# A change to a kernel

A Trainium2 kernel in raw Bass. Each change is traced through the code before it is run; then its result is given, and at the end why.

## The inputs

From the reference program:

~~~python
kernel_name = 'mk_gnn_preln_d1_gnn_r8_5a9f36'
_drawn_inputs = setup_inputs
def setup_inputs(seed: int=0):
    np.random.seed(seed)
    _w = jnp.asarray
    def _rec_inputs():
        import jax
        import jax.numpy as jnp
        _gk = jax.random.key(seed)
        x = -0.000202 + 1 * jax.random.normal(jax.random.fold_in(_gk, 1), (6250, 64), jnp.float32)
        src = jax.random.randint(jax.random.fold_in(_gk, 2), (200000,), 0, 6250, jnp.int32)
        dst = jax.random.randint(jax.random.fold_in(_gk, 3), (200000,), 0, 6250, jnp.int32)
        _o = jnp.argsort(dst, stable=True)
        src = src[_o]
        dst = dst[_o]
        return (x, src, dst)
    x, src, dst = _rec_inputs()
    def _L0_gnn_setup():
        import jax, jax.numpy as jnp
        import numpy as np
        N_NODES = 12500
        N_EDGES = 200000
        D = 64
        def _ngcf_conv(x, W1, W2, src, dst, n_nodes):
            ones = jnp.ones(src.shape[0], dtype=x.dtype)
            deg_out = jnp.clip(jax.ops.segment_sum(ones, src, num_segments=n_nodes), 1.0)
            deg_in = jnp.clip(jax.ops.segment_sum(ones, dst, num_segments=n_nodes), 1.0)
            norm = jax.lax.rsqrt(deg_out[src] * deg_in[dst])
            h_src = x[src]
            h_dst = x[dst]
            msg = (h_src @ W1 + h_src * h_dst @ W2) * norm[:, None]
            agg = jax.ops.segment_sum(msg, dst, num_segments=n_nodes)
            return x @ W1 + agg
        key = jax.random.key(seed)
        ks = jax.random.split(key, 8)
        s = 1.0 / np.sqrt(D)
        return {'x': jax.random.normal(ks[0], (N_NODES, D), dtype=jnp.float32), 'edge_src': jax.random.randint(ks[1], (N_EDGES,), 0, N_NODES, dtype=jnp.int32), 'edge_dst': jax.random.randint(ks[2], (N_EDGES,), 0, N_NODES, dtype=jnp.int32), 'W1_1': jax.random.normal(ks[3], (D, D), dtype=jnp.float32) * s, 'W2_1': jax.random.normal(ks[4], (D, D), dtype=jnp.float32) * s, 'W1_2': jax.random.normal(ks[5], (D, D), dtype=jnp.float32) * s, 'W2_2': jax.random.normal(ks[6], (D, D), dtype=jnp.float32) * s}
    _L0_gnn_all = _L0_gnn_setup()
    _L0_gnn_in = {k: v for k, v in _L0_gnn_all.items() if k in ('W1_1', 'W2_1', 'W1_2', 'W2_2')}
    del _L0_gnn_all
    return {'x': x, 'src': src, 'dst': dst, 'L0_gnn_W1_1': _L0_gnn_in['W1_1'], 'L0_gnn_W2_1': _L0_gnn_in['W2_1'], 'L0_gnn_W1_2': _L0_gnn_in['W1_2'], 'L0_gnn_W2_2': _L0_gnn_in['W2_2']}
def setup_inputs(seed=0):
    import zlib
    import numpy as np
    out = dict(_drawn_inputs(seed))
    spreads = {}
    factors = {}
    for name, (base, spread) in spreads.items():
        noise = np.random.default_rng([zlib.crc32(name.encode()), seed]).standard_normal(out[name].shape)
        drawn = base * np.exp(spread * noise) if base else spread * noise
        out[name] = jnp.asarray(drawn.astype(out[name].dtype))
    for name, factor in factors.items():
        out[name] = (out[name] * factor).astype(out[name].dtype)
    return out
~~~

## The kernel

This version passes the check below. Parts that the changes do not touch are left out, as marked.

~~~python
from contextlib import ExitStack
import concourse.bass as bass
from concourse import mybir
from concourse.alu_op_type import AluOpType as ALU
FP32 = mybir.dt.float32
BF16 = mybir.dt.bfloat16
FP16 = mybir.dt.float16
FP8 = mybir.dt.float8e4
FP8E5 = mybir.dt.float8e5
I32 = mybir.dt.int32
U32 = mybir.dt.uint32
I16 = mybir.dt.int16
# ... lines 13 to 15 left out
NODES, D, EDGES = 6250, 64, 200000
P, Q = 125, 50
BLOCKS = 49
WORDS = 16
PERWORD = 8
GROUPS = BLOCKS * WORDS
TILES, ROWS = 7, 112
PER_TILE = BLOCKS // TILES
SPAN = 384
# ... lines 25 to 28 left out
SROWS = EDGES // ROWLEN
SAMPLES = ROWLEN // GRAIN
LASTBEGIN = (EDGES - SPAN) // GRAIN
LOS_RING = 3
HOT_RING = 4
SAVED_RING = 2
EARLY_TILES = 4
EPS = 1e-5
UNIT = 2.0 ** -9
EDGE_UNIT = 2.0 ** -13
BOTH = 1.0 + 0x3C / 1024.0
MAGIC = 2.0 ** 23
SC0 = 2.0 ** 12
PITCH = 130
PIECE = 7
HALF = 8 * (Q - 1)
COLS = HALF + Q - 1
UNITS = 2 * BLOCKS
USTEPS = BSTEPS // 2
UPT = 2 * PER_TILE
KEYLEN = GROUPS * STEPS * 2
STACKLEN = 2 * PER_TILE * SPAN
# ... lines 51 to 57 stand in the diff
    def __init__(self, eng, sem):
        self.eng, self.sem, self.n = eng, sem, 0
    def __call__(self, ins):
        self.n += 1
        ins.then_inc(self.sem, 1)
        self.eng.wait_ge(self.sem, self.n)
def wait_alone(eng, sem, value, tally):
    eng.wait_ge(sem, value)
    eng.sem_inc(tally, 1)
def node_rows(dram, s, b0, b1):
    rows = 32
    if b1 == BLOCKS and b0 == BLOCKS - 1:
        rows = len(range(128 * b0 + s, NODES, 4))
    return bass.AP(dram.tensor, dram.offset + (128 * b0 + s) * D, [[4 * D, rows], [128 * D, b1 - b0], [1, D]]), rows
def gnn(nc, x, src, dst, w1_1, w2_1, w1_2, w2_2, out):
    weights = (w1_1, w2_1, w1_2, w2_2)
    with ExitStack() as ctx:
        flag = ctx.enter_context(nc.sbuf_tensor("flag", [1, 1], I32))
        with ExitStack() as c:
            fast_path(nc, c, x, src, dst, weights, out, flag)
        ok = nc.values_load(flag[0:1, 0:1], min_val=0, max_val=1)
        with nc.If(ok == 0):
            with ExitStack() as c:
                general_path(nc, general_start(nc, c, x, src, dst, weights, out))
def fast_path(nc, c, x, src, dst, weights, out, flag):
    def sb(name, shape, dt):
        return c.enter_context(nc.sbuf_tensor(name, shape, dt))
    def ps(name, shape, dt=FP32):
        return c.enter_context(nc.psum_tensor(name, shape, dt))
    def sem(name):
        return c.enter_context(nc.semaphore(name))
    stab = nc.dram_tensor("samples", [SROWS, SAMPLES], I32, kind="Internal").ap()
    rtab = nc.dram_tensor("rows_table", [ROWS, 3, SPAN], FP16, kind="Internal").ap()
# ... lines 91 to 96 left out
    late = sb("late", [128, BLOCKS * PITCH], FP16)
    los = sb("los", [128, LOS_RING, BSTEPS, 128], BF16)
    hots = sb("hots", [128, HOT_RING, USTEPS, Q - 1], FP16)
    saved = sb("saved", [128, SAVED_RING, 2, COLS], FP32)
    mixed = sb("mixed", [128, KEYLEN + STACKLEN], BF16)
    work = sb("work", [128, 4 * SPAN], I32)
    p_rows = sb("p_rows_sb", [ROWS, SPAN], BF16)
    q_rows = sb("q_rows", [ROWS, SPAN], FP16)
    rows = sb("rows", [ROWS, 3, SPAN], FP16)
    select = sb("select", [96, WORDS * (Q - 1)], FP16)
# ... lines 107 to 112 left out
    last = sb("last", [SROWS, 1], FP32)
    row_f = sb("row_f", [ROWS, TILES], FP32)
    row_i = sb("row_i", [ROWS, TILES], U32)
    group0 = sb("group0", [ROWS, TILES], FP32)
    offset = sb("offset", [ROWS, TILES], FP32)
    before = sb("before", [ROWS, TILES], FP32)
    begin = sb("begin", [ROWS, TILES], FP32)
    begin_i = sb("begin_i", [ROWS, TILES], U32)
    ident = sb("ident", [128, 128], FP32)
    identb = sb("identb", [128, 128], BF16)
    iota_p = sb("iota_p", [128, 128], BF16)
    onesb = sb("onesb", [128, 1], BF16)
    ones = sb("ones", [128, 1], FP32)
    wt = sb("wt", [128, 2, D], FP32)
    eps = sb("eps", [128, 1], FP32)
    stats = sb("stats", [128, BLOCKS, 6], FP32)
    spread = sb("spread", [128, 2, BLOCKS], FP32)
    neg_mean = sb("neg_mean", [128, BLOCKS], FP32)
    var = sb("var", [128, BLOCKS], FP32)
    std = sb("std", [128, BLOCKS], FP32)
    rstd = sb("rstd", [128, BLOCKS], FP32)
    bound = sb("bound", [128, 1], FP32)
# ... lines 135 to 148 stand in the diff
    fine = []
    for t in range(TILES):
        at = t * 4 * SPAN if t < EARLY_TILES else (BLOCKS - 9 + 2 * (t - EARLY_TILES)) * Q * WORDS
        home = late if t < EARLY_TILES else flat_words
        fine.append(home[0:ROWS, at:at + 4 * SPAN].bitcast(I32).rearrange("p (k e) -> p k e", k=2))
    parts1 = late[:].rearrange("p (q c) -> p q c", c=PITCH)
    los_flat = los[:].rearrange("p a s c -> p (a s c)")
    los_1, los_2 = los_flat[:, BSTEPS * 128:2 * BSTEPS * 128], los_flat[:, 2 * BSTEPS * 128:]
    dst_i = los_2[0:SROWS, 0:2 * ROWLEN].bitcast(I32)
    later = los_2[0:SROWS, 2 * ROWLEN:2 * ROWLEN + GROUPS]
    first = los_2[0:SROWS, 2 * ROWLEN + GROUPS:2 * ROWLEN + 3 * GROUPS].bitcast(FP32)
    window = los_1[0:ROWS, 0:2 * TILES * SAMPLES].bitcast(I32).rearrange("p (t e) -> p t e", t=TILES)
    samples = los_1[0:SROWS, 2 * TILES * SAMPLES:2 * (TILES + 1) * SAMPLES].bitcast(I32)
    junk = los_1[0:ROWS, 2 * (TILES + 1) * SAMPLES:(3 * TILES + 2) * SAMPLES].rearrange("p (t e) -> p t e", t=TILES)
    words_late = flat_words[:, (BLOCKS - 3) * Q * WORDS:].bitcast(FP32)
    wabs = words_late[:, 448:512]
    norms = words_late[:, 512:640]
    of_v = words_late[0:96, 640:640 + 3 * (Q - 1)].rearrange("p (k v) -> p k v", k=3)
    parts0 = los_flat[:, 0:BLOCKS * PITCH].bitcast(FP16).rearrange("p (q c) -> p q c", c=PITCH)
    scaled = los_flat[:, 128 * 64:128 * 64 + 2 * BLOCKS * D].bitcast(FP32).rearrange("p (q f) -> p q f", f=D)
    keys = mixed[:, 0:KEYLEN].rearrange("p (s t) -> p s t", t=2)
    stack = mixed[:, KEYLEN:KEYLEN + STACKLEN].bitcast(FP16).rearrange("p (a j e) -> p a j e", a=2, j=PER_TILE)
    tiles = mixed[:, 0:Q * 128].bitcast(FP8).rearrange("p (a q c) -> p a q c", a=2, c=128)
    tile_words = mixed[:, 0:Q * 128].bitcast(I32).rearrange("p (a q c) -> p a q c", a=2, c=32)
    q_i = work[0:ROWS, 0:SPAN]
    p_i = work[0:ROWS, SPAN:2 * SPAN]
    place = work[0:ROWS, 2 * SPAN:3 * SPAN].bitcast(FP32)
    work_f = work[:].bitcast(FP32)
    s_hi = [work_f[:, i * D:(i + 1) * D] for i in range(2)]
# ... lines 178 to 183 stand in the diff
    turn_t = ps("turn_t", [128, 512])
    iota_bank = ps("iota_bank", [128, 512])
    bound_ps = turn_t[:, 3 * 128:3 * 128 + D]
    row_ps = diff[1][:, 1, 0:TILES]
    iota_pairs = iota_bank[:, 0:64]
    iota_ps = iota_pairs.bitcast(BF16)
    acc = [diff[0][:, i] for i in range(2)]
    turn_z = [diff[1][:, i] for i in range(2)]
    t_ps = [turn_t, slab[0]]
    sum_ps = slab[1]
    dst_in = sem("dst_in")
    consts = sem("consts")
    samples_ready = sem("samples_ready")
    samples_out = sem("samples_out")
    w_in = sem("w_in")
    x_zeroed = sem("x_zeroed")
    x_in = sem("x_in")
    later_ready = sem("later_ready")
    rows_counted = sem("rows_counted")
    row_ready = sem("row_ready")
    window_in = [sem(f"window_in{i}") for i in range(2)]
    begin_ready = sem("begin_ready")
# ... lines 206 to 213 left out
    stack_in = sem("stack_in")
    select_ready = sem("select_ready")
    diff_ready = sem("diff_ready")
    weights_ready = sem("weights_ready")
    words_copied = sem("words_copied")
    hist_added = sem("hist_added")
    turned = sem("turned")
    keys_ready = sem("keys_ready")
    los_ready = sem("los_ready")
    slab_ready = sem("slab_ready")
    slab_saved = sem("slab_saved")
    dve_steps = sem("dve_steps")
    act_steps = sem("act_steps")
    wabs_ready = sem("wabs_ready")
    bound_ready = sem("bound_ready")
    bound_read = sem("bound_read")
    var_ready = sem("var_ready")
    std_ready = sem("std_ready")
    rstd_ready = sem("rstd_ready")
    pool_steps = sem("pool_steps")
    stats_ready = sem("stats_ready")
    normed = sem("normed")
# ... lines 236 to 241 stand in the diff
    tile_ready = sem("tile_ready")
    acc_ready = sem("acc_ready")
    hi_saved = sem("hi_saved")
    s_ready = sem("s_ready")
    clip_ready = sem("clip_ready")
# ... lines 247 to 253 stand in the diff
    hi1_ready = sem("hi1_ready")
    parts1_ready = sem("parts1_ready")
    totals_ready = sem("totals_ready")
    totals_summed = sem("totals_summed")
    y_ready = sem("y_ready")
    y_out = sem("y_out")
    POSITIONS = 2 * BLOCKS
    BEGIN = {t: UPT * (t - 1) - 8 for t in range(2, TILES)}
    DECODE = {u0 + after: (t, step) for t, u0 in BEGIN.items() for step, after in enumerate((0, 1, 2, 8, 9))}
    WEIGH_BESIDE = {u0 // 2 + 5: t for t, u0 in BEGIN.items()}
    TURN_AFTER = {3: 1, **{u0 + 9: t for t, u0 in BEGIN.items()}}
    KEYS_AFTER = {4: 1, **{u0 + 10: t for t, u0 in BEGIN.items()}}
    FETCH_AFTER = {u0 - 6 + 2 * k: (t, k) for t, u0 in BEGIN.items() for k in range(2)}
    FIRST_SCALE, BOUND, SECOND_SCALE = 5, 12, 8
    STATS, PER_BLOCK = 11, 5
    MOMENTS = {38: 0, 39: 1, 40: 2}
    STD_AFTER, STD_BESIDE = 42, 25
    APPLY = 51
    NORM = {APPLY + 3 * i: (i % 2, i // 2) for i in range(2 * (BLOCKS // PIECE))}
    STORES = ((0, 16), (16, 32), (32, 42), (42, 48), (48, 49))
    def slots(m):
        return [((2 * m + i) // STEPS, (2 * m + i) % STEPS) for i in range(2)]
# ... lines 276 to 280 left out
    with nc.Block() as block:
        @block.sync
        def _(sp):
            def load_x():
                sp.wait_ge(x_zeroed, 1)
                for s in range(4):
                    for b0, b1 in ((0, BLOCKS - 1), (BLOCKS - 1, BLOCKS)):
                        part, n = node_rows(x, s, b0, b1)
                        sp.dma_start(x_sb[32 * s:32 * s + n, b0:b1], part).then_inc(x_in, 16)
# ... lines 290 to 294 left out
            for layer in range(2):
                for k in range(2):
                    sp.dma_start(wt[k * D:(k + 1) * D, layer], weights[2 * layer + k]).then_inc(w_in, 16)
# ... lines 298 to 313 left out
            for b0, b1 in STORES:
                sp.wait_ge(y_ready, b1)
                for s in range(4):
                    part, n = node_rows(out, s, b0, b1)
                    sp.dma_start(part, x_sb[32 * s:32 * s + n, b0:b1]).then_inc(y_out, 16)
# ... lines 319 to 321 left out
        def _(pool):
# ... lines 323 to 378 left out
            def moments(n):
                mean_e, mean_o = stats[:, :, 1], stats[:, :, 4]
                if n == 0:
                    pool.wait_ge(stats_ready, BLOCKS)
                    p(nc.gpsimd.tensor_tensor(out=neg_mean[:], in0=mean_e, in1=mean_o, op=ALU.add))
                    p(nc.gpsimd.tensor_tensor(out=spread[:, 0], in0=mean_e, in1=mean_o, op=ALU.subtract))
                elif n == 1:
                    p(nc.gpsimd.tensor_scalar(neg_mean[:], neg_mean[:], -0.5, 0.0, ALU.mult, ALU.add))
                    p(nc.gpsimd.tensor_tensor(out=spread[:, 0], in0=spread[:, 0], in1=spread[:, 0], op=ALU.mult))
                else:
                    p(nc.gpsimd.tensor_tensor(out=spread[:, 1], in0=stats[:, :, 2], in1=stats[:, :, 5], op=ALU.add))
                    p(nc.gpsimd.tensor_scalar(spread[:, 0], spread[:, 0], D / 4.0, 0.0, ALU.mult, ALU.add))
                    nc.gpsimd.tensor_tensor(out=var[:], in0=spread[:, 0], in1=spread[:, 1],
# ... lines 392 to 408 left out
                                    base=0, pattern=[[-1, 128]], channel_multiplier=1).then_inc(consts, 1)
            nc.gpsimd.memset(eps[:], EPS).then_inc(consts, 1)
            pool.wait_ge(consts, 12)
            nc.gpsimd.memset(norms[0:D], 165.0).then_inc(consts, 1)
            pool.wait_ge(consts, 13)
            nc.gpsimd.memset(norms[D:128], 1254.0).then_inc(consts, 1)
            pool.wait_ge(consts, 14)
            nc.gpsimd.memset(x_sb[:, BLOCKS - 1:BLOCKS], 0.0).then_inc(x_zeroed, 1)
            pool.wait_ge(begin_ready, 2)
            for k in range(2):
                fetch(1, k)
            for u in range(UNITS):
                if u % 2 == 1:
                    keep_words(u // 2)
                if u in FETCH_AFTER:
                    fetch(*FETCH_AFTER[u])
                if u in DECODE:
                    decode(*DECODE[u])
                if u in MOMENTS:
                    moments(MOMENTS[u])
                if u == APPLY:
# ... lines 430 to 435 stand in the diff
            nc.vector.memset(stack[0:96], 0.0).then_inc(stack_zeroed, 1)
            nc.vector.memset(onesb[:], 1.0)
            v(nc.vector.memset(ones[:], 1.0))
            dve.wait_ge(consts, 8)
            v(nc.vector.tensor_copy(iota_pairs, iota_p[:].bitcast(FP32)))
            v(nc.vector.tensor_scalar(part_i[:], part_i[:], 31, None, ALU.bitwise_and))
            v(nc.vector.tensor_copy(part_f[:], part_i[:]))
            v(nc.vector.tensor_scalar(mask[:], word_no[:], part_f[:, 0:1], None, ALU.is_equal))
            v(nc.vector.tensor_tensor(out=of_v[0:32, 0], in0=of_v[0:32, 1], in1=of_v[0:32, 1], op=ALU.mult))
            v(nc.vector.tensor_scalar(of_v[0:32, 2], of_v[0:32, 0], -1.0, 1.0, ALU.mult, ALU.add))
            v(nc.vector.tensor_scalar(of_v[32:64, 2], of_v[32:64, 1], 2.0, None, ALU.mult))
            v(nc.vector.memset(of_v[64:96, 2], -1.0))
            nc.vector.tensor_tensor(out=select[:].rearrange("p (w v) -> p w v", w=WORDS),
                                    in0=of_v[:, 2].unsqueeze(1).to_broadcast([96, WORDS, Q - 1]),
                                    in1=mask[:].unsqueeze(2).to_broadcast([96, WORDS, Q - 1]),
                                    op=ALU.mult).then_inc(select_ready, 1)
            dve.wait_ge(dst_in, 32)
            nc.vector.tensor_copy(samples, dst_i[:, GRAIN - 1:ROWLEN:GRAIN]).then_inc(samples_ready, 1)
            v(nc.vector.tensor_copy(last[:], dst_i[:, ROWLEN - 1:ROWLEN]))
            nc.vector.tensor_scalar(later, first, last[:, 0:1], None, ALU.is_gt).then_inc(later_ready, 1)
            v(nc.vector.tensor_scalar(offset[:], group0[:], -1.0, 1.0, ALU.mult, ALU.add))
# ... lines 457 to 494 left out
                key = keys[:, steps, :].unsqueeze(2).to_broadcast([128, BSTEPS, 64, 2])
                val = (iota_ps.rearrange("e (v t) -> e v t", t=2).unsqueeze(1)
                       .to_broadcast([128, BSTEPS, 64, 2]))
                nc.vector.tensor_tensor(out=los[:, b % LOS_RING].rearrange("e s (v t) -> e s v t", t=2),
                                        in0=key, in1=val, op=ALU.is_equal).then_inc(los_ready, 1)
            def norm_stats(b):
                if b == STATS:
                    dve.wait_ge(x_in, 16 * 8)
                for q in range(PER_BLOCK * (b - STATS), min(PER_BLOCK * (b - STATS + 1), BLOCKS)):
                    if q >= 0:
                        nc.vector.bn_stats(stats[:, q], x_sb[:, q]).then_inc(stats_ready, 1)
            def first_scale():
                dve.wait_ge(w_in, 64)
                nc.vector.scalar_tensor_tensor(wabs, wt[:, 0], -1.0, wt[:, 0], ALU.mult, ALU.max).then_inc(wabs_ready, 1)
            def second_scale():
                dve.wait_ge(bound_ready, 1)
                nc.vector.tensor_reduce(out=bound[:], in_=bound_ps, axis=AX.X, op=ALU.max).then_inc(bound_read, 1)
                dve.wait_ge(bound_read, 1)
                v(nc.vector.tensor_scalar(bound[:], bound[:], 2.0 ** -60, None, ALU.max))
                v(nc.vector.tensor_scalar(power[:].bitcast(I32), bound[:].bitcast(I32), 0x7F800000, None,
                                          ALU.bitwise_and))
                v(nc.vector.tensor_scalar(scale1[:].bitcast(I32), power[:].bitcast(I32), -1.0, float(254 << 23),
# ... lines 517 to 535 stand in the diff
                low_hots(b)
                if b == 0:
                    find_begin(1, TILES)
                if b == 2:
                    decode_early(1)
                if b in WEIGH_BESIDE:
                    weigh(WEIGH_BESIDE[b])
                if b == FIRST_SCALE:
                    first_scale()
                if b == SECOND_SCALE:
                    second_scale()
                norm_stats(b)
                if b == STD_BESIDE:
                    dve.wait_ge(std_ready, 1)
                    nc.vector.reciprocal(rstd[:], std[:]).then_inc(rstd_ready, 1)
            dve.wait_ge(words_copied, 2)
            dve.wait_ge(los_ready, BLOCKS)
            dve.wait_ge(diff_ready, UNITS * STEPS // 2)
            unpack(0)
            unpack(1)
            dve.wait_ge(hist_added, BLOCKS + 1)
            v(nc.vector.tensor_tensor(out=degrees[:], in0=hist[:, 0], in1=hist[:, 1], op=ALU.add))
            nc.vector.tensor_scalar(rdo[:], degrees[:], 1.0, None, ALU.max).then_inc(deg_ready, 1)
# ... lines 559 to 565 stand in the diff
                qs = slice(i * PIECE, (i + 1) * PIECE)
                nc.vector.scalar_tensor_tensor(scaled[:, qs], h[:, qs], 0.0,
                                               rdo_sc0[:, qs].unsqueeze(2).to_broadcast([128, PIECE, D]),
                                               ALU.max, ALU.mult).then_inc(scaled_ready, 1)
            def low_piece(i):
                qs = slice(i * PIECE, (i + 1) * PIECE)
                dve.wait_ge(hi0_ready, i + 1)
                nc.vector.tensor_tensor(out=parts0[:, qs, D:2 * D], in0=scaled[:, qs], in1=parts0[:, qs, 0:D],
                                        op=ALU.subtract).then_inc(parts0_ready, 1)
            PIECES = BLOCKS // PIECE
            scaled_piece(0)
            for i in range(1, PIECES):
                scaled_piece(i)
# ... lines 579 to 620 stand in the diff
            for n in range(POSITIONS + 1):
                if n > 0:
                    finish(n - 1)
                if n == BLOCKS:
                    dve.wait_ge(root_ready, BLOCKS)
                    nc.vector.tensor_reduce(out=totals[:, 1:2], in_=deg_in[:], axis=AX.X,
                                            op=ALU.add).then_inc(totals_ready, 1)
                if n == BLOCKS + 4:
                    dve.wait_ge(totals_summed, 1)
                    v(nc.vector.tensor_scalar(checks[:], sum_ps[0:1, 0:2], float(EDGES), None, ALU.is_equal))
                    v(nc.vector.tensor_tensor(out=flag[:], in0=checks[:, 0:1], in1=checks[:, 1:2], op=ALU.mult))
                if n < POSITIONS:
                    if n >= BLOCKS:
# ... lines 634 to 640 stand in the diff
            for t in range(TILES):
                ins = nc.tensor.matmul(row_ps[0:ROWS, t:t + 1], later[:, t * ROWS:(t + 1) * ROWS], onesb[0:SROWS],
                                       start=True, stop=True)
            ins.then_inc(rows_counted, 1)
            def turn(t):
                pe.wait_ge(p_saved, t + 1)
                if t:
                    pe.wait_ge(keys_ready, t)
                if t == 2:
                    pe.wait_ge(bound_read, 1)
                for j in range(STEPS):
                    ins = nc.tensor.matmul(turn_t[:, j * ROWS:(j + 1) * ROWS], p_rows[:, j * 128:(j + 1) * 128],
                                           identb[0:ROWS, 0:ROWS], start=True, stop=True)
                ins.then_inc(turned, 1)
            def weigh_hots(m):
                if m >= 2:
                    pe.wait_ge(weights_ready, m - 1)
                for bank, (u, k) in enumerate(slots(m)):
                    i, t, j = u % 2, u // UPT, u // 2 % PER_TILE
                    if i == 0 and k == 0:
                        if t == 0:
                            pe.wait_ge(first_in[j], 48)
                        else:
                            pe.wait_ge(stack_in, 48 * t)
                    ins = nc.tensor.matmul(diff[m % 2][:, bank, 0:HALF],
                                           stack[0:80, t % 2, j, k * 128:(k + 1) * 128],
                                           select[0:80, i * HALF:(i + 1) * HALF], start=True, stop=True)
                ins.then_inc(diff_ready, 1)
            def products(u):
# ... lines 670 to 674 left out
                for step in range(USTEPS):
# ... lines 676 to 678 left out
                    ins = nc.tensor.matmul(to, los[:, u // 2 % LOS_RING, u % 2 * USTEPS + step], pairs,
                                           start=(step == 0), stop=(step == USTEPS - 1), skip_group_check=True)
                ins.then_inc(slab_ready, 1)
            pe.wait_ge(consts, 9)
            turn(0)
            pe.wait_ge(select_ready, 1)
            for m in range(4):
                weigh_hots(m)
            for u in range(UNITS):
                if u > 0:
                    for m in pairs_beside(u):
                        weigh_hots(m)
                products(u)
                if u == 0:
                    for m in pairs_beside(u):
                        weigh_hots(m)
                if u == BOUND:
                    pe.wait_ge(wabs_ready, 1)
                    pe.wait_ge(consts, 14)
                    nc.tensor.matmul(bound_ps, norms, wabs, start=True, stop=True).then_inc(bound_ready, 1)
                if u in TURN_AFTER:
                    turn(TURN_AFTER[u])
            pe.wait_ge(slab_saved, UNITS)
# ... lines 702 to 722 stand in the diff
                pe.wait_ge(tile_ready, n + 1)
                if n >= 2:
                    pe.wait_ge(s_ready, n - 1)
                if n == BLOCKS:
                    pe.wait_ge(parts1_ready, BLOCKS - 1)
                for q in range(BLOCKS):
                    if n == 0 and q % PIECE == 0:
                        pe.wait_ge(parts0_ready, q // PIECE + 1)
                    if n == BLOCKS and q == BLOCKS - 1:
                        pe.wait_ge(parts1_ready, BLOCKS)
                    ins = nc.tensor.matmul(acc[a][:, 0:width], tiles[:, a, q], parts[:, q, 0:width],
                                           start=(q == 0), stop=(q == BLOCKS - 1))
                    if n and q == EARLY:
                        turn_pair(n - 1)
                    if n and q == LATE:
                        weigh(n - 1)
                    if n == BLOCKS + 2 and q == LATE:
                        pe.wait_ge(totals_ready, 1)
                        nc.tensor.matmul(sum_ps[0:1, 0:2], ones[:], totals[:], start=True,
                                         stop=True).then_inc(totals_summed, 1)
                ins.then_inc(acc_ready, 1)
            turn_pair(POSITIONS - 1)
            weigh(POSITIONS - 1)
        @block.scalar
        def _(act):
            def save_keys(t):
                act.wait_ge(turned, t + 1)
                to = keys[:, t * ROWS * STEPS:(t + 1) * ROWS * STEPS, :].rearrange("e (i j) d -> e j i d", j=STEPS)
                nc.scalar.activation(to, turn_t[:, 0:STEPS * ROWS].rearrange("e (j i) -> e j i", j=STEPS)
                                     .unsqueeze(3).to_broadcast([128, STEPS, ROWS, 2]), ACT.Copy).then_inc(keys_ready, 1)
            def save_weights(m):
# ... lines 754 to 759 left out
                nc.scalar.activation(bass.AP(to.tensor, to.offset, [to.ap[0], [step, 2], [STEPS * BLOCKS, 8], [1, BLOCKS]]),
                                     diff[m % 2][:, :, 0:HALF].rearrange("p i (g v) -> p i g v", v=BLOCKS),
                                     ACT.Relu, scale=BOTH / EDGE_UNIT).then_inc(weights_ready, 1)
            def save_words(u):
                act.wait_ge(slab_ready, u + 1)
                if u // 2 >= SAVED_RING:
                    act.wait_ge(words_copied, u // 2 - SAVED_RING + 1)
                    act.wait_ge(hist_added, u // 2 - SAVED_RING + 2)
                nc.scalar.activation(saved[:, u // 2 % SAVED_RING, u % 2], slab[u % 2][:, 0:COLS], ACT.Copy,
                                     bias=MAGIC).then_inc(slab_saved, 1)
            save_keys(0)
            for m in range(4):
                save_weights(m)
            for u in range(UNITS):
                for m in pairs_beside(u):
                    save_weights(m)
                if u in KEYS_AFTER:
                    save_keys(KEYS_AFTER[u])
                if u == STD_AFTER:
                    act.wait_ge(var_ready, 1)
                    act.wait_ge(consts, 14)
                    nc.scalar.activation(std[:], var[:], ACT.Sqrt, scale=1.0 / D,
                                         bias=eps[:, 0:1]).then_inc(std_ready, 1)
                save_words(u)
            act.wait_ge(deg_ready, 1)
            nc.scalar.activation(rdo[:], rdo[:], ACT.Sqrt).then_inc(deg_rooted, 1)
            for i in range(BLOCKS // PIECE):
# ... lines 787 to 792 stand in the diff
            def save_t(n):
# ... lines 794 to 808 stand in the diff
                    if n == 0:
                        act.wait_ge(scaled_ready, BLOCKS // PIECE)
                        keep_positive(0)
                    act.wait_ge(acc_ready, n + 1)
                    if n >= 2:
                        act.wait_ge(s_ready, n - 1)
                    nc.scalar.activation(s_hi[a], acc[a][:, 0:D], ACT.Copy, scale=unscale).then_inc(hi_saved, 1)
                    if n < BLOCKS:
# ... lines 817 to 824 stand in the diff
        return c.enter_context(nc.sbuf_tensor(name, shape, dt))
    def ps(name, shape, c=c, dt=FP32):
        return c.enter_context(nc.psum_tensor(name, shape, dt))
    def sem(name, c=c):
        return c.enter_context(nc.semaphore(name))
    kit.sb, kit.ps, kit.sem = sb, ps, sem
    kit.src, kit.dst = src, dst
    kit.x_v = x.rearrange("(p q) f -> p (q f)", p=P)
    kit.out_v = out.rearrange("(p q) f -> p (q f)", p=P)
    kit.tally = sem("tally")
    kit.ident = sb("e_ident", [128, 128], FP32)
    kit.ones = sb("e_one", [128, 1], FP32)
    kit.wt = sb("e_wt", [128, 4, D], FP32)
    kit.h = sb("e_h", [128, Q, D], FP32)
    kit.rdo = sb("e_rdo", [128, Q], FP32)
    kit.rdi = sb("e_rdi", [128, Q], FP32)
    h, wt, ident = kit.h, kit.wt, kit.ident
    with ExitStack() as c1:
        sq = sb("e_sq", [P, Q, D], FP32, c1)
        mean = sb("e_mean", [P, Q], FP32, c1)
        var = sb("e_var", [P, Q], FP32, c1)
# ... lines 846 to 852 left out
        with nc.Block() as block:
            @block.sync
            def _(sp):
                sp.dma_start(h[0:P].rearrange("p q f -> p (q f)"), kit.x_v).then_inc(loaded, 16)
                for n, w in enumerate(weights):
                    sp.dma_start(wt[0:D, n, :], w).then_inc(loaded, 16)
# ... lines 859 to 866 left out
            def _(dve):
# ... lines 868 to 878 left out
                v(nc.vector.reciprocal(var[:], var[:]))
# ... lines 880 to 891 left out
def general_path(nc, kit):
    x_v, out_v, src, dst = kit.x_v, kit.out_v, kit.src, kit.dst
    sb, ps, sem, tally = kit.sb, kit.ps, kit.sem, kit.tally
    ident, ones, wt, h, rdo, rdi = kit.ident, kit.ones, kit.wt, kit.h, kit.rdo, kit.rdi
# ... lines 896 to 898 left out
    with ExitStack() as c:
# ... lines 900 to 936 left out
        def scatter(name, to, gather):
            with ExitStack() as c1:
# ... lines 939 to 950 left out
                with nc.Block() as block:
# ... lines 952 to 989 left out
                    def _(dve):
                        with dve.Fori(0, TILES) as t:
# ... lines 992 to 1002 left out
                            nc.vector.tensor_tensor(out=gap[:], in0=spare[:], in1=to_f[:],
                                                    op=ALU.subtract).then_inc(index_steps, 1)
# ... lines 1005 to 1025 left out
        z_ready = sem("e_z_ready", c)
        zt_ready = sem("e_zt_ready", c)
        zo_ready = sem("e_zo_ready", c)
        h_ready = sem("e_h_ready", c)
        for n, (to, r) in enumerate(((src, rdo), (dst, rdi))):
            scatter(f"e_deg{n}", to, False)
            with nc.Block() as block:
                @block.vector
                def _(dve):
                    nc.vector.tensor_scalar(r[0:P], s[:, :, 0], 1.0, None, ALU.max).then_inc(clipped, 1)
                    dve.wait_ge(rooted, n + 1)
                    nc.vector.reciprocal(r[0:P], r[0:P]).then_inc(inverted, 1)
# ... lines 1038 to 1042 left out
        for layer in range(2):
            with nc.Block() as block:
                @block.vector
                def _(dve):
                    nc.vector.tensor_tensor(out=g[:], in0=h[0:P], in1=rdo[0:P].unsqueeze(2).to_broadcast([P, Q, D]),
# ... lines 1048 to 1050 left out
            with ExitStack() as c1:
# ... lines 1052 to 1054 left out
                with nc.Block() as block:
                    @block.vector
                    def _(dve):
                        with dve.Fori(0, Q) as q:
# ... lines 1059 to 1063 left out
                            wait_alone(dve, z_ready, q + layer * Q + 1, tally)
                            nc.vector.tensor_tensor(out=zt[:].unsqueeze(1), in0=z_ps[:, D:2 * D].unsqueeze(1),
                                                    in1=rdi[0:P, col].unsqueeze(2).to_broadcast([P, 1, D]),
# ... lines 1067 to 1071 left out
                            nc.vector.tensor_scalar(h[0:P, col], zo[:].unsqueeze(1), 0.0 if layer == 0 else -3.4e38,
                                                    None, ALU.max).then_inc(h_ready, 1)
                            wait_alone(dve, h_ready, q + layer * Q + 1, tally)
# ... lines 1075 to 1078 left out
                    def _(pe):
                        with pe.Fori(0, Q) as q:
# ... lines 1081 to 1085 left out
                            w1, w2 = wt[0:D, 2 * layer], wt[0:D, 2 * layer + 1]
                            nc.tensor.matmul(z_ps[:, 0:D], tri_t[:, 0], w1, start=True, stop=True)
                            nc.tensor.matmul(z_ps[:, D:2 * D], tri_t[:, 1], w1, start=True, stop=False)
                            nc.tensor.matmul(z_ps[:, D:2 * D], tri_t[:, 2], w2, start=False,
                                             stop=True).then_inc(z_ready, 1)
                    @block.scalar
                    def _(act):
                        with act.Fori(0, Q) as q:
                            wait_alone(act, turned, q + layer * Q + 1, tally)
                            nc.scalar.activation(tri_t[:], tri_ps[:, 0:3 * P].rearrange("f (k p) -> f k p", k=3),
                                                 ACT.Copy).then_inc(tri_t_ready, 1)
# ... lines 1097 to 1122 left out
~~~

## The check

Each version is built for the chip and then run in the instruction-level simulator with its race detector on. The run must end, and the outputs must be finite and agree with the reference within bounds. A version can fail by a data race, a semaphore race, a deadlock, NaN or inf, wrong values, a read of memory that it has not written, or a refusal by the build. The simulator fills memory that was never written with NaN and refuses most reads of bytes that still belong to an earlier tile.

## Change 1, to the kernel above

~~~diff
--- before.py
+++ after.py
@@ -51,7 +51,7 @@
 MID = 24
 LNQ = 10
 EARLY = 26
-LATE = 40
+LATE = 43
 class Kit:
     pass
 class Chain:
@@ -135,14 +135,14 @@
     power = sb("power", [128, 1], FP32)
     scale1 = sb("scale1", [128, 1], FP32)
     unscale1 = sb("unscale1", [128, 1], FP32)
+    w0_parts = sb("w0_parts", [128, 2, D], FP16)
     rdo = sb("rdo", [128, BLOCKS], FP32)
     rdo_sc0 = sb("rdo_sc0", [128, BLOCKS], FP32)
-    rdo_sc1 = sb("rdo_sc1", [128, BLOCKS], FP32)
     deg_in = sb("deg_in", [128, BLOCKS], FP32)
     root_in = sb("root_in", [128, BLOCKS], FP32)
     root = sb("root", [128, BLOCKS], FP32)
     rdi = sb("rdi", [128, BLOCKS], FP32)
-    rdi_sc1 = sb("rdi_sc1", [128, BLOCKS], FP32)
+    rdi_rdo = sb("rdi_rdo", [128, BLOCKS], FP32)
     totals = sb("totals", [128, 2], FP32)
     checks = sb("checks", [1, 2], FP32)
     flat_words = words[:].rearrange("p b q w -> p (b q w)")
@@ -178,6 +178,9 @@
     s_sum = [work_f[:, (2 + i) * D:(3 + i) * D] for i in range(2)]
     g1 = [work_f[:, (4 + i) * D:(5 + i) * D] for i in range(2)]
     pair = [work_f[:, (6 + 2 * i) * D:(8 + 2 * i) * D].rearrange("p (k f) -> p k f", k=2) for i in range(2)]
+    halves_t = [work[:, (10 + 2 * i) * D:(12 + 2 * i) * D].bitcast(FP16).rearrange("p (k f) -> p k f", k=2) for i in range(2)]
+    rdi_h = spread[:, 0]
+    w0_scaled = words_late[:, 1024:1024 + D]
     pair_t = [work_f[:, (10 + 2 * i) * D:(12 + 2 * i) * D] for i in range(2)]
     slab = [ps(f"slab{i}", [128, 512]) for i in range(2)]
     diff = [ps(f"diff{i}", [128, 2, 512]) for i in range(2)]
@@ -236,6 +239,7 @@
     h_ready = sem("h_ready")
     deg_ready = sem("deg_ready")
     deg_rooted = sem("deg_rooted")
+    rdo_kept = sem("rdo_kept")
     scaled_ready = sem("scaled_ready")
     hi0_ready = sem("hi0_ready")
     parts0_ready = sem("parts0_ready")
@@ -247,7 +251,13 @@
     root_ready = sem("root_ready")
     pair_ready = sem("pair_ready")
     t_ready = sem("t_ready")
+    t_hi_saved = sem("t_hi_saved")
+    t_lo_saved = sem("t_lo_saved")
     t_saved = sem("t_saved")
+    rdi_ready = sem("rdi_ready")
+    g_scale = sem("g_scale")
+    h_scale = sem("h_scale")
+    product_ready = sem("product_ready")
     z_ready = sem("z_ready")
     z_used = sem("z_used")
     g1_ready = sem("g1_ready")
@@ -430,6 +440,35 @@
                     pool.wait_ge(rstd_ready, 1)
                 if u in NORM:
                     apply_norm(*NORM[u])
+            def product(n):
+                b, a = n % BLOCKS, n % 2
+                pool.wait_ge(s_ready, n + 1)
+                if n >= 2:
+                    pool.wait_ge(t_ready, n - 1)
+                if n < BLOCKS:
+                    pool.wait_ge(h_ready, n + 1)
+                else:
+                    pool.wait_ge(z_used, min(n - BLOCKS + 1, BLOCKS))
+                nc.gpsimd.tensor_tensor(out=pair[a][:, 1], in0=s_sum[a], in1=h[:, b], op=ALU.mult).then_inc(product_ready, 1)
+            def factors(b):
+                pool.wait_ge(rdi_ready, b + 1)
+                nc.gpsimd.tensor_tensor(out=rdi_rdo[:, b:b + 1], in0=rdi[:, b:b + 1], in1=rdo[:, b:b + 1],
+                                        op=ALU.mult).then_inc(g_scale, 1)
+                nc.gpsimd.tensor_scalar(rdi_h[:, b:b + 1], rdi[:, b:b + 1], unscale1[:, 0:1], UNIT, ALU.mult,
+                                        ALU.mult).then_inc(h_scale, 1)
+            def low_part(b):
+                pool.wait_ge(hi1_ready, b + 1)
+                nc.gpsimd.tensor_tensor(out=parts1[:, b, D:2 * D], in0=g1[b % 2], in1=parts1[:, b, 0:D],
+                                        op=ALU.subtract).then_inc(parts1_ready, 1)
+            pool.wait_ge(rdo_kept, 1)
+            for n in range(POSITIONS):
+                if n == BLOCKS:
+                    low_part(n - 1)
+                product(n)
+                if n < BLOCKS:
+                    factors(n)
+                if 0 < n < BLOCKS:
+                    low_part(n - 1)
         @block.vector
         def _(dve):
             v = Chain(dve, dve_steps)
@@ -517,19 +556,23 @@
                                           ALU.mult, ALU.add))
                 v(nc.vector.tensor_scalar(scale1[:], scale1[:], 2.0 ** 14, None, ALU.mult))
                 v(nc.vector.tensor_scalar(unscale1[:], power[:], 2.0 ** -14 / UNIT, None, ALU.mult))
-            def unpack(n):
+                v(nc.vector.tensor_scalar(w0_scaled, wt[:, 0], scale1[:, 0:1], None, ALU.mult))
+                v(nc.vector.tensor_copy(w0_parts[:, 0], w0_scaled))
+                v(nc.vector.tensor_tensor(out=w0_parts[:, 1], in0=w0_scaled, in1=w0_parts[:, 0], op=ALU.subtract))
+            def unpack(n, fields=range(4)):
                 if n >= 2:
                     dve.wait_ge(acc_ready, n - 1)
                 packed = words[:, n % BLOCKS].rearrange("p q w -> p (q w)").bitcast(I32).rearrange(
                     "p (q w) -> p q w", w=WORDS // 2)
-                for s in range(4):
+                for s in fields:
                     to = tile_words[:, n % 2, :, 8 * s:8 * s + 8]
                     if s == 0:
                         ins = nc.vector.tensor_scalar(to, packed, 0x03030303, None, ALU.bitwise_and)
                     else:
                         ins = nc.vector.tensor_scalar(to, packed, 2 * s, 0x03030303, ALU.logical_shift_right,
                                                       ALU.bitwise_and)
-                ins.then_inc(tile_ready, 1)
+                if 3 in fields:
+                    ins.then_inc(tile_ready, 1)
             find_begin(0, 1)
             decode_early(0)
             for b in range(BLOCKS):
@@ -559,7 +602,8 @@
             nc.vector.memset(parts0[:, :, 128:129], 1.0 / UNIT)
             nc.vector.tensor_reduce(out=totals[:, 0:1], in_=degrees[:], axis=AX.X, op=ALU.add)
             dve.wait_ge(deg_rooted, 1)
-            v(nc.vector.reciprocal(rdo[:], rdo[:]))
+            nc.vector.reciprocal(rdo[:], rdo[:]).then_inc(rdo_kept, 1)
+            dve.wait_ge(rdo_kept, 1)
             v(nc.vector.tensor_scalar(rdo_sc0[:], rdo[:], SC0, None, ALU.mult))
             dve.wait_ge(normed, BLOCKS // PIECE)
             def scaled_piece(i):
@@ -579,42 +623,41 @@
                 low_piece(i - 1)
             low_piece(PIECES - 1)
             dve.wait_ge(words_copied, BLOCKS)
-            nc.vector.tensor_scalar(rdo_sc1[:], rdo[:], scale1[:, 0:1], None, ALU.mult)
             def sums(n):
                 b, a = n % BLOCKS, n % 2
                 unscale = 1.0 / (SC0 * UNIT) if n < BLOCKS else unscale1[:, 0:1]
                 dve.wait_ge(hi_saved, n + 1)
                 if n < BLOCKS:
-                    dve.wait_ge(root_ready, n + 1)
                     dve.wait_ge(h_ready, n + 1)
                 if n >= 2:
                     dve.wait_ge(t_ready, n - 1)
+                    dve.wait_ge(product_ready, n - 1)
                 nc.vector.scalar_tensor_tensor(s_sum[a], acc[a][:, D:2 * D], unscale, s_hi[a],
                                                ALU.mult, ALU.add).then_inc(s_ready, 1)
                 if n < BLOCKS:
+                    dve.wait_ge(root_ready, n + 1)
                     nc.vector.tensor_scalar(root[:, b:b + 1], root_in[:, b:b + 1], 1.0, None,
                                             ALU.max).then_inc(clip_ready, 1)
+                    dve.wait_ge(clip_ready, n + 1)
                 dve.wait_ge(s_ready, n + 1)
-                nc.vector.tensor_tensor(out=pair[a][:, 1], in0=s_sum[a], in1=h[:, b], op=ALU.mult)
-                if n < BLOCKS:
-                    dve.wait_ge(clip_ready, n + 1)
                 nc.vector.scalar_tensor_tensor(pair[a][:, 0], h[:, b], root[:, b:b + 1], s_sum[a],
                                                ALU.mult, ALU.add).then_inc(pair_ready, 1)
                 if n < BLOCKS:
-                    v(nc.vector.reciprocal(rdi[:, b:b + 1], root[:, b:b + 1]))
-                    v(nc.vector.tensor_tensor(out=rdi_sc1[:, b:b + 1], in0=rdi[:, b:b + 1], in1=rdo_sc1[:, b:b + 1],
-                                              op=ALU.mult))
+                    nc.vector.reciprocal(rdi[:, b:b + 1], root[:, b:b + 1]).then_inc(rdi_ready, 1)
+            def low_turned(n):
+                a = n % 2
+                dve.wait_ge(t_hi_saved, n + 1)
+                nc.vector.tensor_tensor(out=halves_t[a][:, 1], in0=t_ps[a][:, 0:128], in1=halves_t[a][:, 0],
+                                        op=ALU.subtract).then_inc(t_lo_saved, 1)
             def finish(n):
                 b, a = n % BLOCKS, n % 2
                 dve.wait_ge(z_ready, n + 1)
                 if n < BLOCKS:
+                    dve.wait_ge(g_scale, n + 1)
                     if n >= 2:
-                        dve.wait_ge(hi1_ready, n - 1)
-                    nc.vector.tensor_scalar(g1[a], turn_z[a][:, 0:D], rdi_sc1[:, b:b + 1], 0.0,
+                        dve.wait_ge(parts1_ready, n - 1)
+                    nc.vector.tensor_scalar(g1[a], turn_z[a][:, 0:D], rdi_rdo[:, b:b + 1], 0.0,
                                             ALU.mult, ALU.max).then_inc(g1_ready, 1)
-                    dve.wait_ge(hi1_ready, n + 1)
-                    nc.vector.tensor_tensor(out=parts1[:, b, D:2 * D], in0=g1[a], in1=parts1[:, b, 0:D],
-                                            op=ALU.subtract).then_inc(parts1_ready, 1)
                 else:
                     nc.vector.scalar_tensor_tensor(x_sb[:, b], turn_z[a][:, 0:D], rdi[:, b:b + 1], x_sb[:, b],
                                                    ALU.mult, ALU.add).then_inc(y_ready, 1)
@@ -634,7 +677,11 @@
                         dve.wait_ge(z_used, min(n - BLOCKS + 1, BLOCKS))
                     sums(n)
                     if n + 2 < POSITIONS:
-                        unpack(n + 2)
+                        unpack(n + 2, (0, 1))
+                    if n < BLOCKS:
+                        low_turned(n)
+                    if n + 2 < POSITIONS:
+                        unpack(n + 2, (2, 3))
         @block.tensor
         def _(pe):
             pe.wait_ge(later_ready, 1)
@@ -702,21 +749,34 @@
             def turn_pair(n):
                 a = n % 2
                 pe.wait_ge(pair_ready, n + 1)
+                pe.wait_ge(product_ready, n + 1)
                 if n >= 2:
-                    pe.wait_ge(t_saved, n - 1)
+                    pe.wait_ge(t_hi_saved, min(n - 1, BLOCKS))
+                    pe.wait_ge(t_lo_saved, min(n - 1, BLOCKS))
+                if n - 2 >= BLOCKS:
+                    pe.wait_ge(t_saved, n - 1 - BLOCKS)
                 nc.tensor.transpose(t_ps[a][:, 0:128], pair[a].rearrange("p k f -> p (k f)"),
                                     ident[:]).then_inc(t_ready, 1)
             def weigh(n):
                 a = n % 2
-                pe.wait_ge(t_saved, n + 1)
+                if n < BLOCKS:
+                    pe.wait_ge(t_lo_saved, n + 1)
+                else:
+                    pe.wait_ge(t_saved, n + 1 - BLOCKS)
                 if n >= 2:
                     if n - 2 < BLOCKS:
                         pe.wait_ge(z_used, n - 1)
                     else:
                         pe.wait_ge(y_ready, n - 1 - BLOCKS)
                         pe.wait_ge(z_used, BLOCKS)
-                nc.tensor.matmul(turn_z[a][:, 0:D], pair_t[a], wt[:, n // BLOCKS], start=True,
-                                 stop=True).then_inc(z_ready, 1)
+                if n < BLOCKS:
+                    for half in range(2):
+                        for part in range(2):
+                            ins = nc.tensor.matmul(turn_z[a][:, 0:D], halves_t[a][:, half], w0_parts[:, part],
+                                                   start=(half + part == 0), stop=(half + part == 2))
+                    ins.then_inc(z_ready, 1)
+                else:
+                    nc.tensor.matmul(turn_z[a][:, 0:D], pair_t[a], wt[:, 1], start=True, stop=True).then_inc(z_ready, 1)
             for n in range(POSITIONS):
                 a, layer = n % 2, n // BLOCKS
                 parts, width = (parts0, 2 * D + 1) if layer == 0 else (parts1, 2 * D)
@@ -787,6 +847,13 @@
                 qs = slice(i * PIECE, (i + 1) * PIECE)
                 act.wait_ge(scaled_ready, i + 1)
                 nc.scalar.activation(parts0[:, qs, 0:D], scaled[:, qs], ACT.Copy).then_inc(hi0_ready, 1)
+            def save_layer(n):
+                act.wait_ge(g1_ready, n + 1)
+                nc.scalar.activation(parts1[:, n, 0:D], g1[n % 2], ACT.Copy).then_inc(hi1_ready, 1)
+                act.wait_ge(h_scale, n + 1)
+                act.wait_ge(pair_ready, n + 1)
+                act.wait_ge(product_ready, n + 1)
+                nc.scalar.activation(h[:, n], turn_z[n % 2][:, 0:D], ACT.Relu, scale=rdi_h[:, n:n + 1]).then_inc(z_used, 1)
             def keep_positive(n):
                 act.wait_ge(normed, BLOCKS // PIECE)
                 nc.scalar.activation(h[:, n], h[:, n], ACT.Relu).then_inc(h_ready, 1)
@@ -794,15 +861,15 @@
                 act.wait_ge(t_ready, n + 1)
                 if n >= 2:
                     act.wait_ge(z_ready, n - 1)
-                nc.scalar.activation(pair_t[n % 2], t_ps[n % 2][:, 0:128], ACT.Copy).then_inc(t_saved, 1)
+                if n < BLOCKS:
+                    nc.scalar.activation(halves_t[n % 2][:, 0], t_ps[n % 2][:, 0:128], ACT.Copy).then_inc(t_hi_saved, 1)
+                else:
+                    nc.scalar.activation(pair_t[n % 2], t_ps[n % 2][:, 0:128], ACT.Copy).then_inc(t_saved, 1)
             for n in range(POSITIONS + 1):
                 if n:
                     save_t(n - 1)
-                    if n - 1 < BLOCKS:
-                        act.wait_ge(g1_ready, n)
-                        nc.scalar.activation(parts1[:, n - 1, 0:D], g1[(n - 1) % 2], ACT.Copy).then_inc(hi1_ready, 1)
-                        nc.scalar.activation(h[:, n - 1], turn_z[(n - 1) % 2][:, 0:D], ACT.Relu,
-                                             scale=rdi[:, n - 1:n]).then_inc(z_used, 1)
+                if n == BLOCKS:
+                    save_layer(n - 1)
                 if n < POSITIONS:
                     b, a = n % BLOCKS, n % 2
                     unscale = 1.0 / (SC0 * UNIT) if n < BLOCKS else unscale1[:, 0:1]
@@ -817,8 +884,10 @@
                         nc.scalar.activation(deg_in[:, b:b + 1], acc[a][:, 2 * D:2 * D + 1], ACT.Copy)
                         nc.scalar.activation(root_in[:, b:b + 1], acc[a][:, 2 * D:2 * D + 1],
                                              ACT.Sqrt).then_inc(root_ready, 1)
-                    if n + 1 < BLOCKS:
-                        keep_positive(n + 1)
+                if 0 < n < BLOCKS:
+                    save_layer(n - 1)
+                if n + 1 < BLOCKS:
+                    keep_positive(n + 1)
 def general_start(nc, c, x, src, dst, weights, out):
     kit = Kit()
     def sb(name, shape, dt, c=c):
~~~

### Trace

1. Hunks in order.
- `LATE` 40 to 43.
- `w0_parts` and `rdi_rdo` are added; `rdo_sc1` and `rdi_sc1` go.
- `halves_t` shares bytes with `pair_t` in `work`; `rdi_h` is `spread[:, 0]`; `w0_scaled` lies in `words_late`.
- Seven semaphores are added.
- Pool gets `product`, `factors`, `low_part`.
- DVE: the scaled weight split, `unpack` in two parts, `rdo_kept`, `sums` with the `root_ready` wait moved, `low_turned`, a shorter `finish`.
- PE: new waits in `turn_pair`; four fp16 matmuls in `weigh` for layer 0.
- ACT: `save_layer` and `keep_positive` run after the acc reads; `save_t` writes fp16 in layer 0.

2. Shapes. `work` is I32. `halves_t[0]` is columns 640 to 768, which is 128 words or 256 fp16, two [128,128] halves; `halves_t[1]` is 768 to 896. Operands are [128,128] and `w0_parts[:, part]` [128,64], giving [128,64] in one bank. `start` is true only at (0,0) and `stop` only at (1,1). All four products are summed, so the group is well formed.

3. `w0_scaled`. Three blocks of 50·16 two-byte words make 2400, or 1200 fp32. Columns 1024 to 1088 fit, clear of `of_v` (640 to 787) and `norms` (512 to 640). The `fine` tiles end below block 46. The bytes lie in block 48, filled near u=97. DVE finishes the three `v` steps at b=8, before its `los_ready` for block 48. Products, slab, saved copy and word packing follow that increment, so the overlay is dead by then. `wt` was covered by `dve.wait_ge(w_in, 64)` at b=5.

4. Arithmetic. `turn_z` now carries scale1. `g1` is z·scale1·rdi·rdo, as before. For h, `rdi_h` is rdi·unscale1·UNIT, and `unscale1` is power·2^-14/UNIT while `scale1` is 2^14/power, so the product is rdi/scale1. Column sums of 165|W1|+1254|W2| are near 9000, so scale1 is about 2 and scaled weights stay below a few units. The pair entries are tens at most, within fp16. Two fp16 parts on each side keep about 22 bits. Values hold.

5. Waits in layer 0, trip n=10.
- DVE(10): `finish(9)` needs z_ready 10, g_scale 10, parts1_ready 8. Then `sums(10)`, fields 0 and 1 of tile 12, `low_turned(10)` on t_hi_saved 11, fields 2 and 3.
- t_hi_saved 11 comes from `save_t(10)` in ACT(11), on t_ready 11 from PE(11) at q=26. PE(11) needs tile_ready 12, given in DVE(9). `turn_pair(10)` needs pair_ready 11 and product_ready 11, both from `sums(10)` and Pool(10).
- ACT(10) ends with `save_layer(9)`: g1_ready 10 was given before `sums(10)`; h_scale 10 comes from `factors(9)` on rdi_ready 10.
- Pool(10): `product(10)`, `factors(10)`, then `low_part(9)` on hi1_ready 10. No ring forms.
First trips: `keep_positive(0)` precedes acc 0 and `keep_positive(1)` closes ACT(0), so h_ready 2 is available to trip 1.

6. Turn of layers. PE(49) starts on parts1_ready 48, from `low_part(47)` in Pool(48). At q=43 `weigh(48)` needs t_lo_saved 49, given by DVE(48) after `save_t(48)`. Then `finish(48)` gives g1_ready 49, `save_layer(48)` gives hi1_ready 49, Pool(49) begins with `low_part(48)` and gives parts1_ready 49, awaited at q=48. Since 43 is before 48, this closes. `product(49)` waits z_used 1.

7. Layer 1 counts. `turn_pair(51)` waits t_saved 51-1-49=1, which is `save_t(49)`. `weigh(49)` waits t_saved 1. `weigh(51)` waits y_ready 1. At n=97 the values are t_saved 47 in `turn_pair` and 49 in `weigh`; all are reachable.

8. Buffer reuse. `save_t(n)` waits z_ready n-1, so `weigh(n-2)` has read both halves before hi or `pair_t` is rewritten; `low_turned` follows it through t_hi_saved. `pair[a][:, 1]` is rewritten after t_ready n-1. `s_sum[a]` is rewritten after t_ready and product_ready n-1. `g1[a]` waits parts1_ready n-1, after both readers. h[:, n] is overwritten after pair_ready and product_ready. `spread` was last read for `var`, and Pool later waits rstd_ready, which descends from var_ready.

9. Same-engine reads. `finish` in layer 1 reads `rdi` with no direct wait on rdi_ready. Its earlier wait on g_scale n+1 followed Pool's wait on rdi_ready, so completion is known. `reciprocal` of `root` follows the clip_ready wait. `rdo` is waited by Pool and DVE through rdo_kept.

10. PSUM. Does PE overwrite acc before ACT has read column 128? Formerly s_ready implied root_ready. Now `nc.vector.scalar_tensor_tensor(s_sum[a], acc[a][:, D:2 * D]` precedes `dve.wait_ge(root_ready, n + 1)`. PE(n+2) also waits tile_ready n+3, given by `unpack(n+2)` after that wait in DVE(n). The overwrite is ordered.

11. Can the two reads overlap? After `hi_saved`, ACT issues the `deg_in` and `root_in` reads of `acc[a]` while DVE reads `acc[a]` for `s_sum`: the same bank and quadrants, with nothing between them. The Trainium skill's PSUM page says that on the chip ScalarE-read against VectorE-read in one bank and quadrant raises the collision too. Both are reads, so no byte depends on their order; the danger holds only if the check counts two reads as a bank conflict. This stays open.

12. Other banks. `t_ps[a]`: DVE reads after t_hi_saved, and PE rewrites after t_lo_saved. `turn_z[a]`: ACT reads after g1_ready, and PE after z_used. Both are serial. Pool touches only SBUF in its new operations, and each DVE operation has at most one PSUM input. SBUF growth is 60 bytes.

13. Weighing. Deadlock, values, reuse and legality all close. The riskiest new access is the DVE read of `acc[a]` beside ACT's two reads. As a data hazard it closes through tile_ready and the wait on root_ready; as a read-against-read bank collision it does not. The forecast is a pass, with that conflict as the main way to fail.

Verdict before the run: it passes the check (chance of passing: 60 in 100).

### Result

The version failed with a data race.

~~~text
PsumBankConflict: PSUM bank conflict (core 0): DVE READ(diff0) and the earlier Activation READ(diff0) both use PSUM bank 2, partitions 0-31, and nothing orders them: the earlier instruction is Activation instruction #265 and engine DVE is only synchronized with Activation instructions through #263.
Prior Instruction I-13471 : ACT Activation out=[dt.float32@root_in_set:[[49, 128], [1, 1]]] in=[dt.float32@diff0_set+128:[[1024, 128], [1, 1]], 0, 1, 0] func=ActivationFunctionType.Sqrt  update:S[root_ready]++1
Current Instruction I-1553 : DVE TensorScalarPtr wait:S[h_ready]>=1 out=[dt.float32@work_set+128:[[1536, 128], [1, 64]]] in=[dt.float32@diff0_set+64:[[1024, 128], [1, 64]], 0.125, dt.float32@work_set:[[1536, 128], [1, 64]]] op0=AluOpType.mult reverse0=False op1=AluOpType.add reverse1=False apply_transpose=False is_tensor_scalar_addr=False is_scalar_tensor_tensor=True is_tensor_tensor_scan=False negate_second_output=False  update:S[s_ready]++1
~~~

## Trying a fix

Step 11 of the trace found it. DVE's `s_sum` read of `diff0` is synchronized only through Activation #263, while #265, the `root_in` Sqrt, reads the same PSUM bank 2. The wait on `root_ready` must again precede that DVE read.

~~~diff
--- before.py
+++ after.py
@@ -629,4 +629,5 @@
                 dve.wait_ge(hi_saved, n + 1)
                 if n < BLOCKS:
+                    dve.wait_ge(root_ready, n + 1)
                     dve.wait_ge(h_ready, n + 1)
                 if n >= 2:
@@ -636,5 +637,4 @@
                                                ALU.mult, ALU.add).then_inc(s_ready, 1)
                 if n < BLOCKS:
-                    dve.wait_ge(root_ready, n + 1)
                     nc.vector.tensor_scalar(root[:, b:b + 1], root_in[:, b:b + 1], 1.0, None,
                                             ALU.max).then_inc(clip_ready, 1)
~~~

The wait on `root_ready` orders both ACT reads before DVE's read, and `s_ready` then carries that order to PE. In ACT(n), `root_ready` n+1 is given before `save_layer(n-1)`, so the earlier wait closes no ring. Layer 1 has no degree read. No count or space changes. The message came at n = 0, so a later fault in the new Pool, `halves_t` or `save_layer` code could still show; a pass is likely. Chance of passing: 85 in 100.

The patched version passed the check.

The pass confirms that restoring `dve.wait_ge(root_ready, n + 1)` ahead of the `s_sum[a]` read ends the conflict, and that the check finds no second fault behind it. The two edits ran together, and the patched version was not run on a chip. The patch is a cure. It gives up only the overlap of DVE's read with ACT's two degree reads; the rest of the change stays.

## Why change 1 failed

By the Trainium skill's PSUM page, two engines may not use one bank and quadrant at the same time, reads against reads included. Before the change, the wait on `root_ready` stood ahead of the `s_sum[a]` read and covered `deg_in` too, since ACT is strict FIFO. On a chip (not run) an overlap would, by that page, raise `PSUM_COLLISION`, status 1004, and mostly return wrong data to the readers.

The trace in hindsight. Step 11 reached the exact pair and cited the page's rule, then left it open: "the danger holds only if the check counts two reads as a bank conflict". Step 13 still forecast a pass, with that conflict as the main way to fail. That condition is false: by the page's rule two unordered reads of one bank and quadrant are a danger on the chip whatever the check counts, and no byte need depend on their order.

The check's failure list names a data race without speaking of bank conflicts, but the page cited says that a ScalarE read collides with a VectorE read. That was reason enough to weigh the case as a failure, already at n=0.

Step 10 asked only whether PE overwrites `acc` too early, and that answer stands. Steps 1 and 5 are wrong in a detail of ACT's order: `save_layer(48)` runs before the `acc` read of ACT(49), through `if n == BLOCKS:`, and ACT(10) ends with `keep_positive(11)`, after `save_layer(9)`. Neither slip bears on the failure.

To carry over. When a wait is moved past a PSUM access, list every access by another engine to that bank and quadrant that the wait had covered, and treat any that nothing else orders as a conflict, a read against a read included.
